# Reworked tail of the last FFN tile: split PSUM evacuation, inline layernorm statistics and fused normalise-plus-residual

A Trainium2 kernel in raw Bass, reviewed for correctness before it was run.

## The reference

~~~python
import numpy as np
import jax
import jax.numpy as jnp
def _softmax(x, axis=-1):
    return jax.nn.softmax(x, axis=axis)
def _gelu(x):
    return jax.nn.gelu(x, approximate=True)
def _silu(x):
    return jax.nn.silu(x)
def _sigmoid(x):
    return jax.nn.sigmoid(x)
def _layernorm(x, axis=-1, eps=1e-05):
    m = jnp.mean(x, axis=axis, keepdims=True)
    v = jnp.var(x, axis=axis, keepdims=True)
    return (x - m) / jnp.sqrt(v + eps)
def _scatter_add(tgt, idx, src, axis=0):
    return tgt.at[idx].add(src)
def _segment_sum(src, seg, n):
    return jax.ops.segment_sum(src, seg, n)
kernel_name = 'mk_sandwich_d1_jaxref_r8_6a41fa'
def setup_inputs(seed: int=0):
    np.random.seed(seed)
    _w = jnp.asarray
    def _L0_attn_setup():
        import jax, jax.numpy as jnp
        import numpy as np
        D_MODEL = 128
        NUM_HEADS = 16
        D_K = D_MODEL // NUM_HEADS
        key = jax.random.key(seed)
        ks = jax.random.split(key, 9)
        B, T = (2, 256)
        s = 1.0 / np.sqrt(D_MODEL)
        return {'x': jax.random.normal(ks[0], (B, T, D_MODEL), dtype=jnp.float32), 'w_q': jax.random.normal(ks[1], (D_MODEL, D_MODEL), dtype=jnp.float32) * s, 'b_q': jnp.zeros((D_MODEL,), dtype=jnp.float32), 'w_k': jax.random.normal(ks[2], (D_MODEL, D_MODEL), dtype=jnp.float32) * s, 'b_k': jnp.zeros((D_MODEL,), dtype=jnp.float32), 'w_v': jax.random.normal(ks[3], (D_MODEL, D_MODEL), dtype=jnp.float32) * s, 'b_v': jnp.zeros((D_MODEL,), dtype=jnp.float32), 'w_o': jax.random.normal(ks[4], (D_MODEL, D_MODEL), dtype=jnp.float32) * s, 'b_o': jnp.zeros((D_MODEL,), dtype=jnp.float32)}
    _L0_attn_in = _L0_attn_setup()
    def _L0_ffn_setup():
        import jax, jax.numpy as jnp
        import numpy as np
        HIDDEN = 128
        MOE_INTER = 64
        SHARED_INTER = 256
        N_EXPERTS = 32
        TOP_K = 6
        N_GROUP = 8
        TOPK_GROUP = 4
        ROUTED_SCALE = 2.5
        def _relu2(x):
            return jnp.square(jax.nn.relu(x))
        def _router(x, gate_w, e_bias):
            T = x.shape[0]
            logits = x.astype(jnp.float32) @ gate_w.astype(jnp.float32).T
            scores = jax.nn.sigmoid(logits)
            sc = scores + e_bias[None, :]
            g = sc.reshape(T, N_GROUP, N_EXPERTS // N_GROUP)
            group_scores = jax.lax.top_k(g, 2)[0].sum(-1)
            group_idx = jax.lax.top_k(group_scores, TOPK_GROUP)[1]
            group_mask = jnp.zeros_like(group_scores).at[jnp.arange(T)[:, None], group_idx].set(1.0)
            score_mask = jnp.repeat(group_mask, N_EXPERTS // N_GROUP, axis=1)
            masked = jnp.where(score_mask > 0, sc, 0.0)
            topk_idx = jax.lax.stop_gradient(jax.lax.top_k(masked, TOP_K)[1])
            topk_w = jnp.take_along_axis(scores, topk_idx, axis=1)
            topk_w = topk_w / (topk_w.sum(-1, keepdims=True) + 1e-20)
            topk_w = topk_w * ROUTED_SCALE
            return (topk_idx, topk_w)
        if __name__ == '__main__':
            out = reference(**setup_inputs())
            print(out.shape, out.dtype)
        key = jax.random.key(seed)
        ks = jax.random.split(key, 6)
        s = 0.02
        return {'hidden_states': jax.random.normal(ks[0], (2, 128, HIDDEN), jnp.float32), 'gate_w': jax.random.normal(ks[1], (N_EXPERTS, HIDDEN), jnp.float32) * s, 'e_bias': jnp.zeros((N_EXPERTS,), jnp.float32), 'up_w': jax.random.normal(ks[2], (N_EXPERTS, MOE_INTER, HIDDEN), jnp.float32) * s, 'down_w': jax.random.normal(ks[3], (N_EXPERTS, HIDDEN, MOE_INTER), jnp.float32) * s, 'shared_up_w': jax.random.normal(ks[4], (SHARED_INTER, HIDDEN), jnp.float32) * s, 'shared_down_w': jax.random.normal(ks[5], (HIDDEN, SHARED_INTER), jnp.float32) * s}
    _L0_ffn_in = _L0_ffn_setup()
    _d = {'L0_attn_x': _L0_attn_in['x'], 'L0_attn_w_q': _L0_attn_in['w_q'], 'L0_attn_b_q': _L0_attn_in['b_q'], 'L0_attn_w_k': _L0_attn_in['w_k'], 'L0_attn_b_k': _L0_attn_in['b_k'], 'L0_attn_w_v': _L0_attn_in['w_v'], 'L0_attn_b_v': _L0_attn_in['b_v'], 'L0_attn_w_o': _L0_attn_in['w_o'], 'L0_attn_b_o': _L0_attn_in['b_o'], 'L0_ffn_gate_w': _L0_ffn_in['gate_w'], 'L0_ffn_e_bias': _L0_ffn_in['e_bias'], 'L0_ffn_up_w': _L0_ffn_in['up_w'], 'L0_ffn_down_w': _L0_ffn_in['down_w'], 'L0_ffn_shared_up_w': _L0_ffn_in['shared_up_w'], 'L0_ffn_shared_down_w': _L0_ffn_in['shared_down_w']}
    _x0 = _d['L0_attn_x']
    _d['L0_attn_x'] = jax.random.normal(jax.random.fold_in(jax.random.key(seed), 1), (16, 256, 128), dtype=_x0.dtype)
    del _x0
    return _d
def reference(L0_attn_x, L0_attn_w_q, L0_attn_b_q, L0_attn_w_k, L0_attn_b_k, L0_attn_w_v, L0_attn_b_v, L0_attn_w_o, L0_attn_b_o, L0_ffn_gate_w, L0_ffn_e_bias, L0_ffn_up_w, L0_ffn_down_w, L0_ffn_shared_up_w, L0_ffn_shared_down_w):
    def _L0_attn_ref(x, w_q, b_q, w_k, b_k, w_v, b_v, w_o, b_o):
        import jax, jax.numpy as jnp
        import numpy as np
        D_MODEL = 128
        NUM_HEADS = 16
        D_K = D_MODEL // NUM_HEADS
        B, T, D = x.shape
        H, dk = (NUM_HEADS, D_K)
        def proj(w, b):
            y = jnp.einsum('btd,ed->bte', x, w) + b
            return y.reshape(B, T, H, dk).transpose(0, 2, 1, 3)
        q = proj(w_q, b_q)
        k = proj(w_k, b_k)
        v = proj(w_v, b_v)
        scores = jnp.einsum('bhtd,bhsd->bhts', q, k) / jnp.sqrt(jnp.float32(dk))
        attn = jax.nn.softmax(scores, axis=-1)
        out = jnp.einsum('bhts,bhsd->bhtd', attn, v)
        out = out.transpose(0, 2, 1, 3).reshape(B, T, D)
        return jnp.einsum('btd,ed->bte', out, w_o) + b_o
    def _L0_ffn_ref(hidden_states, gate_w, e_bias, up_w, down_w, shared_up_w, shared_down_w):
        import jax, jax.numpy as jnp
        import numpy as np
        HIDDEN = 128
        MOE_INTER = 64
        SHARED_INTER = 256
        N_EXPERTS = 32
        TOP_K = 6
        N_GROUP = 8
        TOPK_GROUP = 4
        ROUTED_SCALE = 2.5
        def _relu2(x):
            return jnp.square(jax.nn.relu(x))
        def _router(x, gate_w, e_bias):
            T = x.shape[0]
            logits = x.astype(jnp.float32) @ gate_w.astype(jnp.float32).T
            scores = jax.nn.sigmoid(logits)
            sc = scores + e_bias[None, :]
            g = sc.reshape(T, N_GROUP, N_EXPERTS // N_GROUP)
            group_scores = jax.lax.top_k(g, 2)[0].sum(-1)
            group_idx = jax.lax.top_k(group_scores, TOPK_GROUP)[1]
            group_mask = jnp.zeros_like(group_scores).at[jnp.arange(T)[:, None], group_idx].set(1.0)
            score_mask = jnp.repeat(group_mask, N_EXPERTS // N_GROUP, axis=1)
            masked = jnp.where(score_mask > 0, sc, 0.0)
            topk_idx = jax.lax.stop_gradient(jax.lax.top_k(masked, TOP_K)[1])
            topk_w = jnp.take_along_axis(scores, topk_idx, axis=1)
            topk_w = topk_w / (topk_w.sum(-1, keepdims=True) + 1e-20)
            topk_w = topk_w * ROUTED_SCALE
            return (topk_idx, topk_w)
        if __name__ == '__main__':
            out = reference(**setup_inputs())
            print(out.shape, out.dtype)
        B, S, H = hidden_states.shape
        x = hidden_states.reshape(-1, H)
        T = x.shape[0]
        topk_idx, topk_w = _router(x, gate_w, e_bias)
        combine = jnp.zeros((T, N_EXPERTS), topk_w.dtype).at[jnp.arange(T)[:, None], topk_idx].add(topk_w)
        h = _relu2(jnp.einsum('th,eih->tei', x, up_w))
        h = h * combine[:, :, None]
        moe_out = jnp.einsum('tei,ehi->th', h, down_w)
        shared = _relu2(x @ shared_up_w.T) @ shared_down_w.T
        return (moe_out + shared).reshape(B, S, H)
    x = L0_attn_x
    x = x + _layernorm(_L0_attn_ref(_layernorm(x, axis=-1), L0_attn_w_q, L0_attn_b_q, L0_attn_w_k, L0_attn_b_k, L0_attn_w_v, L0_attn_b_v, L0_attn_w_o, L0_attn_b_o), axis=-1)
    x = x + _layernorm(_L0_ffn_ref(_layernorm(x, axis=-1), L0_ffn_gate_w, L0_ffn_e_bias, L0_ffn_up_w, L0_ffn_down_w, L0_ffn_shared_up_w, L0_ffn_shared_down_w), axis=-1)
    return x
_drawn_inputs = setup_inputs
def setup_inputs(seed=0):
    import zlib
    import numpy as np
    out = dict(_drawn_inputs(seed))
    spreads = {'L0_attn_b_q': (0.0, 0.1),
     'L0_attn_b_k': (0.0, 0.1),
     'L0_attn_b_v': (0.0, 0.1),
     'L0_attn_b_o': (0.0, 0.1),
     'L0_ffn_e_bias': (0.0, 0.1)}
    factors = {}
    for name, (base, spread) in spreads.items():
        noise = np.random.default_rng([zlib.crc32(name.encode()), seed]).standard_normal(out[name].shape)
        drawn = base * np.exp(spread * noise) if base else spread * noise
        out[name] = jnp.asarray(drawn.astype(out[name].dtype))
    for name, factor in factors.items():
        out[name] = (out[name] * factor).astype(out[name].dtype)
    return out
~~~

## The kernel before

This version passed the check below.

Parts that the change does not touch are left out, as marked.

~~~python
from contextlib import ExitStack
import numpy as np
import concourse.bass as bass
from concourse import mybir
F32 = mybir.dt.float32
BF16 = mybir.dt.bfloat16
F32R = mybir.dt.float32r
I32 = mybir.dt.int32
ALU = mybir.AluOpType
ACT = mybir.ActivationFunctionType
AX = mybir.AxisListType
P = 128
NB, T, D = 16, 256, 128
H, DK = 16, 8
TH = T // P
NT = NB * TH
NBLK = H // 2
UB = NBLK // 2
NU = 2 * NB
SLOTS = 6
Q_PARTS = (0, 0, 0, 1, 1, 2)
K_PARTS = (0, 1, 2, 0, 1, 0)
QK_ROWS = SLOTS * DK
M_ROWS = 3
DIFF_ROWS = QK_ROWS + M_ROWS
HALF = P // 2
RING = 6
XSLOT = 2
LEAD = 3
S1_RING, S2_RING = 3, 2
SCALE = float(DK) ** -0.5
KEY_HEADS = (1, 0)
VC = 32
E, EI, GROUPS, TOPG, TOPK = 32, 64, 8, 4, 6
ROUTED_SCALE = 2.5
SI = 256
TILE = 512
NTILE = NB * T // TILE
C4 = TILE // P
RBLK = E * EI // P
SBLK = SI // P
FBLK = RBLK + SBLK
HRING = URING = 4
CGROUP, CRING = 2, 4
NGROUP = RBLK // CGROUP
ROOT_SCALE = ROUTED_SCALE ** 0.5
AHEAD = 4
FIRST = TH * AHEAD
ROUTE_AT = ((3, 4, 5, 6, 7, 8, 9, 11),
            (0, 1, 2, 3, 4, 5, 6, 8))
SPREAD_AT = (13, 11)
NORM_Y_AT = ((3, 4, 5, 6), (1, 3, 4, 5))
NORM_X1_AT = ((12, 13, 14, 15), (11, 12, 13, 14))
ROUTE_FIRST = {(NB - 3, 12): 0, (NB - 3, 14): 1, (NB - 2, 1): 2, (NB - 2, 4): 3, (NB - 2, 8): 4, (NB - 2, 9): 5,
               (NB - 2, 10): 6, (NB - 2, 12): 7}
PREP = (5, 8)
NORM_S = (1, 4, 7, 8)
LAG = 3
HIGH_MASK = -(1 << 12)
CUT = TILE // P
NCUT = -(-FBLK // CUT)
CUT_BATCH = 4
EPS = 1e-5
RSQRT_MAGIC = 0x5F3759DF
ONE_TWICE = float(np.array([0x3F803F80], np.uint32).view(np.float32)[0])
LN_LINKS = 5
RT_LINKS = 16
ABSENT, TAKEN = -3.0e38, 3.0e38
# ... lines 69 to 75 left out
def block_kernel(nc, x, wq, wk, wv, wo, bq, bk, bv, bo, gate, ebias, up, shup, down, shdown,
                 ident_f, ident_b, out):
    with ExitStack() as ctx:
        def sb(name, shape, dt=F32):
            return ctx.enter_context(nc.sbuf_tensor(name, shape, dt))
        def ps(name, shape):
            return ctx.enter_context(nc.psum_tensor(name, shape, F32))
        def sem(name):
            return ctx.enter_context(nc.semaphore(name))
        q_scratch = nc.dram_tensor("q_scratch", (NB, SLOTS, 4, DK, UB, T), BF16).ap()
        k_scratch = nc.dram_tensor("k_scratch", (NB, SLOTS, 4, DK, UB, T), BF16).ap()
        c_scratch = nc.dram_tensor("c_scratch", (NTILE, NGROUP, 2, CGROUP, TILE), F32).ap()
# ... lines 88 to 135 left out
        G_ALL, E_ALL = GROUPS + 8 - TOPG, E + 8 - TOPK
# ... lines 137 to 213 left out
        x2T_done = sem("x2T_done")
        xT_kept = sem("xT_kept")
        xcut_done = sem("xcut_done")
        xhi_done = sem("xhi_done")
        xlo_done = sem("xlo_done")
        logit_done = sem("logit_done")
        e_done = sem("e_done")
        score_done = sem("score_done")
        root_done = sem("root_done")
        wsum_done = sem("wsum_done")
        wroot_done = sem("wroot_done")
        c_done = sem("c_done")
        c_written = sem("c_written")
        c_loaded = [sem(f"c_loaded{i}") for i in range(CRING)]
        cT_done = sem("cT_done")
        cT_kept = sem("cT_kept")
        up_done = sem("up_done")
        rect_done = sem("rect_done")
        sq_done = sem("sq_done")
        down_done = sem("down_done")
        fT_kept = sem("fT_kept")
        f_done = sem("f_done")
        ln4_done = sem("ln4_done")
        fn_done = sem("fn_done")
        fn_last = sem("fn_last")
        ln4_last = sem("ln4_last")
        ot_done = sem("ot_done")
        ot_last = sem("ot_last")
        stored = [sem(f"stored{i}") for i in range(2)]
        N_WQK, N_WA, N_WB = 5, 5, 9
        N_PARTS = 16 * 6
        Y_ALL = NB
        block = ctx.enter_context(nc.Block())
        def x1_bank(i):
            return pX[:, :] if i < 2 else pF[(i - 1) % 2]
        def part3(eng, wait, b):
            wait(part2_done, b + 1)
            eng.tensor_tensor(q_parts[b % 2][:, 2], q_rest[:, :], q_parts[b % 2][:, 1], ALU.subtract)
            eng.tensor_tensor(k_parts[b % 2][:, 2], k_rest[:, :], k_parts[b % 2][:, 1],
                              ALU.subtract).then_inc(part3_done, 1)
        def norm_chain(eng, wait, link, st, work, rs, nm, before_write=None, fused=False):
            v, t, m, d, half = work
            even, odd = st[:, :, 0:3], st[:, :, 3:6]
            eng.tensor_tensor(d, even[:, :, 1], odd[:, :, 1], ALU.subtract)
            eng.tensor_tensor(m, even[:, :, 1], odd[:, :, 1], ALU.add)
            link(eng.tensor_tensor(v, even[:, :, 2], odd[:, :, 2], ALU.add))
            eng.tensor_tensor(d, d, d, ALU.mult)
            eng.tensor_scalar(m, m, -0.5, None, ALU.mult)
            link(eng.tensor_scalar(v, v, 1.0 / D, EPS, ALU.mult, ALU.add))
            link(eng.tensor_scalar(d, d, 0.25, None, ALU.mult))
            link(eng.tensor_tensor(v, v, d, ALU.add))
            if before_write:
                wait(*before_write)
            if not fused:
                link(eng.tensor_tensor(rs, v, power[:, 0:v.shape[-1]], ALU.pow))
                return eng.tensor_tensor(nm, m, rs, ALU.mult)
            eng.tensor_scalar(half, v, -0.5, None, ALU.mult)
            link(eng.tensor_scalar(rs.bitcast(I32), v.bitcast(I32), -0.5, float(RSQRT_MAGIC), ALU.mult, ALU.add))
            for _ in range(3):
                link(eng.tensor_tensor(t, rs, rs, ALU.mult))
                link(eng.tensor_tensor(t, t, half, ALU.mult))
                link(eng.scalar_tensor_tensor(out=rs, in0=t, scalar=1.5, in1=rs, op0=ALU.add, op1=ALU.mult))
            return eng.tensor_tensor(nm, m, rs, ALU.mult)
        @block.sync
        def _(sp):
            xd = x.rearrange("(n p) d -> p n d", p=P)
            sp.dma_start(xbig[:, 0:TH], xd[:, 0:TH]).then_inc(xq_loaded[0], 16)
            sp.dma_start(idf[:, :], ident_f).then_inc(wqk_loaded, 16)
            sp.dma_start(wq_sb[:, :], wq).then_inc(wqk_loaded, 16)
            sp.dma_start(wk_sb[:, :], wk).then_inc(wqk_loaded, 16)
            sp.dma_start(bqk_sb[:, 0:1], bq.unsqueeze(1)).then_inc(wqk_loaded, 16)
            sp.dma_start(bqk_sb[:, 1:2], bk.unsqueeze(1)).then_inc(wqk_loaded, 16)
            sp.dma_start(xbig[:, TH:FIRST], xd[:, TH:FIRST]).then_inc(xq_loaded[1], 16)
            sp.dma_start(wv_sb[:, :], wv).then_inc(wa_loaded, 16)
            sp.dma_start(bv_sb[:, :], bv.unsqueeze(0).to_broadcast((P, D))).then_inc(wa_loaded, 16)
            sp.dma_start(idb[:, :], ident_b).then_inc(wa_loaded, 16)
            sp.dma_start(wo_sb[:, :], wo).then_inc(wa_loaded, 16)
            sp.dma_start(bo_sb[:, :], bo.unsqueeze(0).to_broadcast((P, D))).then_inc(wa_loaded, 16)
            sp.dma_start(xbig[:, FIRST:NT], xd[:, FIRST:NT]).then_inc(xq_loaded[2], 16)
            def write_parts(b):
                sp.wait_ge(part3_done, b + 1)
# ... lines 295 to 356 left out
            def load_c(i, g):
# ... lines 358 to 360 left out
                if n >= CRING:
                    ti, tg = divmod(n - CRING, NGROUP)
                    sp.wait_ge(rect_done, FBLK * ti + SBLK + CGROUP * (tg + 1))
                sp.dma_start(c_ring[n % CRING][:, :, :],
                             c_scratch[i, g].rearrange("r k t -> r (k t)").unsqueeze(0).to_broadcast((EI, 2, CGROUP * TILE))
                             ).then_inc(c_loaded[n % CRING], 16)
            def store(i):
                sp.wait_ge(ot_done, i + 1)
                sp.dma_start(od[:, C4 * i:C4 * (i + 1)], ot[i % 2][:, :, :]).then_inc(stored[i % 2], 16)
            for i in range(NTILE):
                write_c(i)
# ... lines 372 to 376 left out
            for half in range(2):
                sp.wait_ge(ot_last, half + 1)
                c = C4 // 2 * half
                sp.dma_start(od[:, NT - C4 + c:NT - C4 // 2 + c], ot[(NTILE - 1) % 2][:, c:c + C4 // 2]
                             ).then_inc(stored[(NTILE - 1) % 2], 16)
            sp.wait_ge(stored[0], 16 * (NTILE // 2))
            sp.wait_ge(stored[1], 16 * (NTILE // 2 + 1))
        @block.gpsimd
        def _(pool):
            nc.gpsimd.memset(tiny[:, 0:1], 0.0).then_inc(tiny_set, 1)
            for i in range(RING):
                ins = nc.gpsimd.memset(kp[i][:, :, :].rearrange("p a b -> p (a b)").bitcast(F32), ONE_TWICE)
# ... lines 389 to 397 left out
            def split_max(u):
                pool.wait_ge(max_done, 2 * UB * (u + 1))
                if u >= 1:
                    pool.wait_ge(mT_done, u)
                link = Link(pool, mparts_link, 3 * u)
                m, zero = mneg[u % 2], m_zero[:, :, :, :]
# ... lines 404 to 406 left out
                nc.gpsimd.tensor_tensor(m_parts[:, :, :, 2], m_rest[:, :, :, :], m_parts[:, :, :, 1],
                                        ALU.subtract).then_inc(mparts_done, 1)
            def norm(i, link_sem, stats_sem, st, work, rs, nm, used, ready):
                link = Link(pool, link_sem, LN_LINKS * i)
                pool.wait_ge(stats_sem, i + 1)
                norm_chain(nc.gpsimd, pool.wait_ge, link, st[:, :, :],
                           [w[:, :] for w in work], rs[:, :], nm[:, :],
                           (used, i) if i >= 1 else None).then_inc(ready, 1)
                assert link.n == LN_LINKS
            def part2(b):
                pool.wait_ge(rest_done, b + 1)
                nc.gpsimd.tensor_copy(q_parts[b % 2][:, 1], q_rest[:, :])
                nc.gpsimd.tensor_copy(k_parts[b % 2][:, 1], k_rest[:, :]).then_inc(part2_done, 1)
            def norm_x(b):
                pool.wait_ge(ln1_rest_done, 2)
                pool.wait_ge(xnT_done, b)
                for th in range(TH):
                    t = TH * b + th
# ... lines 425 to 433 left out
            def root_of_sum(i):
                pool.wait_ge(wsum_done, i + 1)
                nc.gpsimd.tensor_tensor(w_root[:, :], w_sum[:, :], power[:, 0:C4], ALU.pow).then_inc(wroot_done, 1)
            def residual1(i):
                pool.wait_ge(yn_done, i + 1)
                xi = xbig[:, C4 * i:C4 * (i + 1)]
                nc.gpsimd.tensor_tensor(xi, xi, yn[:, :, :], ALU.add).then_inc(x1_done, 1)
            def residual2(i):
                pool.wait_ge(fn_done, i + 1)
                if i >= 2:
                    pool.wait_ge(stored[i % 2], 16 * (i // 2))
                nc.gpsimd.tensor_tensor(ot[i % 2][:, :, :], xbig[:, C4 * i:C4 * (i + 1)], fn[:, :, :],
                                        ALU.add).then_inc(ot_done, 1)
            def chain_x(n, t0, t1):
                pool.wait_ge(ln1_stats, n + 1)
                norm_chain(nc.gpsimd, pool.wait_ge, Link(pool, ln1_rest_link, LN_LINKS * n), stats[:, t0:t1],
                           [w[:, t0:t1] for w in (nw_v, nw_t, nw_m, nw_d, nw_h)],
                           rs1[:, t0:t1], nm1[:, t0:t1]).then_inc(ln1_rest_done, 1)
            chain_x(0, TH, FIRST)
            for u in range(NU):
                split_max(u)
                if u == 0:
                    part3(nc.gpsimd, pool.wait_ge, 2)
                    chain_x(1, FIRST, NT)
                if u % 2 == 0 and u >= 2:
                    if u // 2 + 2 < NB:
                        part2(u // 2 + 2)
                        part3(nc.gpsimd, pool.wait_ge, u // 2 + 2)
                    if u // 2 + 3 < NB:
                        norm_x(u // 2 + 3)
                for i in range(2):
                    if u == 2 * PREP[i] + 3:
                        chain_y(i)
                    if u == 2 * PREP[i] + 5:
                        residual1(i)
                    if u == 2 * PREP[i] + 7:
                        chain_x1(i)
            root_of_sum(0)
            chain_y(2)
            for i in range(NTILE):
                if i + 2 < NTILE:
                    residual1(i + 2)
                if i + 1 < NTILE:
                    root_of_sum(i + 1)
                if i + 2 < NTILE:
                    chain_x1(i + 2)
                if i >= 1:
                    chain_f(i - 1)
                if i + 3 < NTILE:
                    chain_y(i + 3)
                if i >= 1:
                    residual2(i - 1)
        @block.scalar
        def _(act):
            def normalise(out_, in_, rs, nm):
                return nc.scalar.activation(out_, in_, ACT.Identity, bias=nm, scale=rs)
            def copy(out_, in_):
                return nc.scalar.activation(out_, in_, ACT.Copy)
            def norm_x(b):
                act.wait_ge(*((ln1_done, 1) if b == 0 else (ln1_rest_done, 1 if TH * b < FIRST else 2)))
                if b >= 1:
                    act.wait_ge(xnT_done, b)
                for th in range(TH):
                    t = TH * b + th
                    ins = normalise(xn[:, th], xbig[:, t], rs1[:, t:t + 1], nm1[:, t:t + 1])
                ins.then_inc(xn_done, 1)
            def keep_xnT(b):
                act.wait_ge(xnT_done, b + 1)
                if b >= 3:
                    act.wait_ge(v_done, b - 2)
                copy(xnT[b % 3][:, :], pX[:, 0:T]).then_inc(xnT_kept, 1)
            def part1_q(b):
                act.wait_ge(qk_done, b + 1)
                if b >= 2:
                    act.wait_ge(scratch_done[b % 2], N_PARTS * (b // 2))
                nc.scalar.activation(q_parts[b % 2][:, 0], pX[:, 0:T], ACT.Identity, bias=bqk_sb[:, 0:1])
            def part1_k(b):
# ... lines 511 to 515 left out
            def part2(b):
                assert b < AHEAD
                act.wait_ge(rest_done, b + 1)
                copy(q_parts[b % 2][:, 1], q_rest[:, :])
                copy(k_parts[b % 2][:, 1], k_rest[:, :]).then_inc(part2_done, 1)
            def keep_mT(u):
                act.wait_ge(mT_done, u + 1)
                if u >= 2:
                    act.wait_ge(m_packed[(u - 2) % RING], 2 * 16 * ((u - 2) // RING + 1))
                copy(mT_sb[u % 2][:, :], pXb[0:2 * M_ROWS * UB, 0:T]).then_inc(mT_kept, 1)
            def exp(b, s):
                j, hh = s // 2, KEY_HEADS[s % 2]
# ... lines 528 to 531 left out
                nc.scalar.activation(probs[j][:, hh], pS2[n % S2_RING][:, :, :], ACT.Exp,
                                     scale=SCALE).then_inc(exp_done, 1)
            def keep_oT(b, half):
                act.wait_ge(pv_done, 4 * b + 2 * half + 2)
                if b >= 1:
                    act.wait_ge(o_done, TH * b)
                copy(oT_sb[:, 2 * half:2 * half + 2, :], pO[:, :, :]).then_inc(oT_kept, 1)
            def keep_onT(b):
                act.wait_ge(onT_done, b + 1)
                if b >= 1:
                    act.wait_ge(y_done, b)
                copy(onT[:, :], pY[:, 0:T]).then_inc(onT_kept, 1)
            def norm_y(i, c):
                if c == 0:
# ... lines 546 to 559 left out
            def keep_xT(i):
                act.wait_ge(x2T_done, i + 1)
                if i >= 1:
                    act.wait_ge(logit_done, i)
                    act.wait_ge(xlo_done, i)
                copy(xT[:, :], x1_bank(i)).then_inc(xT_kept, 1)
            def high_x(i):
                act.wait_ge(xcut_done, i + 1)
                if i >= 2:
                    act.wait_ge(up_done, FBLK * (i - 1))
                copy(x_hi[i % 2], x_cut[:, :]).then_inc(xhi_done, 1)
            def high_up(c):
                act.wait_ge(wcut_done, c + 1)
                blocks = slice(CUT * c, min(CUT * (c + 1), FBLK))
                copy(up_hi[:, blocks].rearrange("p a b -> p (a b)"),
                     w_cut[:, 0:P * (blocks.stop - blocks.start)]).then_inc(whi_done, 1)
            def exp_logits(i):
# ... lines 577 to 580 left out
            def keep_cT(i):
                act.wait_ge(cT_done, i + 1)
                if i >= 1:
                    act.wait_ge(c_written, 16 * i)
                copy(cT[:, :], pX[0:E, 0:TILE]).then_inc(cT_kept, 1)
            def root_score(i):
                act.wait_ge(score_done, i + 1)
                nc.scalar.activation(root[:, :, :], score[:, :, :], ACT.Sqrt).then_inc(root_done, 1)
            def square(n):
                act.wait_ge(rect_done, n + 1)
                if n == 0:
                    act.wait_ge(wlo_done, NCUT)
                if n >= HRING:
                    act.wait_ge(down_done, n - HRING + 1)
                nc.scalar.activation(h_sb[n % HRING], r_sb[n % URING][:, :], ACT.Square).then_inc(sq_done, 1)
            def keep_fT(i):
                act.wait_ge(down_done, FBLK * (i + 1))
                if i >= 1:
                    act.wait_ge(f_done, i)
                copy(fT_sb[:, :], pF[i % 2]).then_inc(fT_kept, 1)
            def norm_f(i, c):
                if c == 0:
                    act.wait_ge(ln4_done, i + 1)
                    if i >= 1:
                        act.wait_ge(ot_done, i)
                ins = normalise(fn[:, c], pN[:, D * c:D * (c + 1)], rs4[:, c:c + 1], nm4[:, c:c + 1])
                if i == NTILE - 1:
                    ins.then_inc(fn_last, 1)
                elif c == C4 - 1:
                    ins.then_inc(fn_done, 1)
            act.wait_ge(tiny_set, 1)
            nc.scalar.activation(tiny[:, 1:2], tiny[:, 0:1], ACT.Exp)
            act.wait_ge(wqk_loaded, 16 * N_WQK)
            act.wait_ge(xq_loaded[0], 16)
            for b in range(AHEAD):
                if b == 1:
                    act.wait_ge(xq_loaded[1], 16)
                if b == AHEAD - 1:
                    keep_mT(0)
                norm_x(b)
                keep_xnT(b)
                part1(b)
                if b + 1 < AHEAD:
                    part2(b)
            keep_mT(1)
            act.wait_ge(xq_loaded[2], 16)
            for b in range(NB):
                proj = b + AHEAD < NB
                last = b == NB - 1
                for s in range(H):
                    exp(b, s)
                    if s == 3 and b >= 1:
                        keep_oT(b - 1, 1)
# ... lines 634 to 665 left out
            for i in range(NTILE):
                for k in range(FBLK):
                    square(FBLK * i + k)
                    if i == 0:
                        if k == 0:
                            keep_oT(NB - 1, 1)
                        if k == 7:
                            keep_onT(NB - 1)
                    if i == 0 and k == 1:
                        keep_xT(1)
                    if i + 1 < NTILE:
                        if k == (2 if i == 0 else 0):
                            exp_logits(i + 1)
                        if k == (5 if i == 0 else 3):
                            root_score(i + 1)
                        if k == 15:
                            high_x(i + 1)
                        if k == SPREAD_AT[i >= 1]:
                            keep_cT(i + 1)
                    if i + 2 < NTILE:
                        if k in NORM_Y_AT[i >= 1]:
                            norm_y(i + 2, NORM_Y_AT[i >= 1].index(k))
                        if k in NORM_X1_AT[i >= 1]:
                            norm_x1(i + 2, NORM_X1_AT[i >= 1].index(k))
                        if k == 17 - (i >= 1):
                            keep_xT(i + 2)
                    if i >= 1:
                        if k == 2:
                            keep_fT(i - 1)
                        if 14 <= k < 14 + C4:
                            norm_f(i - 1, k - 14)
            keep_fT(NTILE - 1)
            for c in range(C4):
                norm_f(NTILE - 1, c)
        @block.vector
        def _(dve):
            def rest(b):
                dve.wait_ge(part1_done, b + 1)
                if b >= 1:
                    dve.wait_ge(part3_done, b)
                for i, (left, parts) in enumerate(((q_rest, q_parts[b % 2]), (k_rest, k_parts[b % 2]))):
                    ins = nc.vector.scalar_tensor_tensor(out=left[:, :], in0=pX[:, T * i:T * (i + 1)],
                                                         scalar=bqk_sb[:, i:i + 1], in1=parts[:, 0],
                                                         op0=ALU.add, op1=ALU.subtract)
                ins.then_inc(rest_done, 1)
            def keep_v(b):
                dve.wait_ge(v_done, b + 1)
                if b >= 2:
                    dve.wait_ge(pv_done, 4 * (b - 1))
                nc.vector.tensor_tensor(vv[b % 2][:, :, :, 0:DK],
                                        pY[:, 0:T].rearrange("p (a h d) -> p a h d", a=TH, h=H),
                                        bv_sb[:, :].rearrange("p (h d) -> p h d", h=H).unsqueeze(1)
                                        .to_broadcast((P, TH, H, DK)),
                                        ALU.add).then_inc(v_kept, 1)
            def row_max(u, k, hh):
                if k == 0 and hh == 0 and u >= 2:
                    dve.wait_ge(mparts_done, u - 1)
                n = 2 * (UB * u + k) + hh
                dve.wait_ge(s1_done, n + 1)
                nc.vector.tensor_reduce(mneg[u % 2][:, :, hh, k], pS1[n % S1_RING][:, :].rearrange("p (a s) -> p a s", a=TH),
                                        AX.X, ALU.max, negate=True).then_inc(max_done, 1)
            def norm_o(b, th):
                dve.wait_ge(o_done, TH * b + th + 1)
# ... lines 729 to 733 left out
                nc.vector.tensor_tensor(o_sb[:, th].rearrange("p (h d) -> p h d", h=H), o[:, :, 0:DK],
                                        o_rec[:, th].unsqueeze(2).to_broadcast((P, H, DK)),
                                        ALU.mult).then_inc(o_kept, 1)
            def keep_y(b):
                dve.wait_ge(y_done, b + 1)
                nc.vector.tensor_tensor(ybig[:, TH * b:TH * (b + 1)],
                                        pY[:, 0:T].rearrange("p (a e) -> p a e", a=TH),
                                        bo_sb[:, :].unsqueeze(1).to_broadcast((P, TH, D)),
                                        ALU.add).then_inc(y_kept, 1)
            def stats_y(i):
                dve.wait_ge(y_kept, 2 * (i + 1))
# ... lines 745 to 756 left out
            def stats_f(i):
                dve.wait_ge(f_done, i + 1)
                if i >= 1:
                    dve.wait_ge(ln4_done, i)
                for c in range(C4):
                    ins = nc.vector.bn_stats(stats4[:, c, :], pN[:, D * c:D * (c + 1)])
# ... lines 763 to 771 left out
            def route(link, i, step):
# ... lines 773 to 806 left out
                if step == 6:
                    link(nc.vector.tensor_reduce(w_sum[:, :], comb[:, :, :], AX.X, ALU.add))
                    nc.vector.tensor_scalar(w_sum[:, :], w_sum[:, :], 1e-20, None, ALU.add).then_inc(wsum_done, 1)
                if step == 7:
                    dve.wait_ge(wroot_done, i + 1)
                    nc.vector.scalar_tensor_tensor(out=root_c[:, :, :], in0=root_c[:, :, :], scalar=ROOT_SCALE,
                                                   in1=w_root[:, :].unsqueeze(2).to_broadcast((P, C4, E)),
                                                   op0=ALU.mult, op1=ALU.mult).then_inc(c_done, 1)
                    assert link.n == RT_LINKS, link.n
            def cut_x(i):
# ... lines 817 to 825 left out
                if i >= 2:
                    dve.wait_ge(up_done, FBLK * (i - 1))
                nc.vector.tensor_tensor(x_lo[i % 2], xT[:, :], x_cut[:, :], ALU.subtract).then_inc(xlo_done, 1)
            def cut_up(c):
                if c == 0:
# ... lines 831 to 839 left out
                nc.vector.tensor_tensor(up_lo[:, blocks].rearrange("p a b -> p (a b)"), up_in[c], bits,
                                        ALU.subtract).then_inc(wlo_done, 1)
            def rect(i, k):
                n = FBLK * i + k
# ... lines 844 to 855 left out
                nc.vector.scalar_tensor_tensor(out=r_sb[n % URING][:, :], in0=pU[n % URING], scalar=0.0,
                                               in1=c_ring[group % CRING][:, at], op0=ALU.max,
                                               op1=ALU.mult).then_inc(rect_done, 1)
            link = Link(dve, ln1_link, 0)
            dve.wait_ge(xq_loaded[0], 16)
            for t in range(TH):
                ins = nc.vector.bn_stats(stats[:, t, :], xbig[:, t])
            link(ins)
            norm_chain(nc.vector, dve.wait_ge, link, stats[:, 0:TH],
                       [w[:, 0:TH] for w in (nw_v, nw_t, nw_m, nw_d, nw_h)],
                       rs1[:, 0:TH], nm1[:, 0:TH], fused=True).then_inc(ln1_done, 1)
            dve.wait_ge(xq_loaded[1], 16)
            for t in range(TH, FIRST):
# ... lines 869 to 914 left out
                    if (b, s) in ROUTE_FIRST:
                        route(rt, 0, ROUTE_FIRST[b, s])
            for i in range(NTILE):
                rt = Link(dve, rt_link, RT_LINKS * (i + 1))
                for k in range(FBLK):
                    rect(i, k)
                    if i == 0:
                        if k in (4, 5):
                            norm_o(NB - 1, k - 4)
                        if k == 10:
                            keep_y(NB - 1)
                    if i + 1 < NTILE and k in ROUTE_AT[i >= 1]:
                        route(rt, i + 1, ROUTE_AT[i >= 1].index(k))
                    if i + 1 < NTILE and k == 14:
                        cut_x(i + 1)
                    if i == 0 and k == 0:
                        stats_y(2)
                    if i + 3 < NTILE and k == 15:
                        stats_y(i + 3)
                    if i + 2 < NTILE:
                        if k == 7:
                            stats_x1(i + 2)
                    if i >= 1 and k == 10:
                        stats_f(i - 1)
            stats_f(NTILE - 1)
            dve.wait_ge(f_stats, NTILE)
            norm_chain(nc.vector, dve.wait_ge, Link(dve, ln4_last, 0), stats4[:, :, :], [w[:, :] for w in work4],
                       rs4[:, :], nm4[:, :], (fn_done, NTILE - 1), fused=True).then_inc(ln4_done, 1)
            for half in range(2):
                dve.wait_ge(fn_last, C4 // 2 * (half + 1))
                if half == 0:
                    dve.wait_ge(stored[(NTILE - 1) % 2], 16 * (NTILE // 2 - 1))
                cs = slice(C4 // 2 * half, C4 // 2 * (half + 1))
                nc.vector.tensor_tensor(ot[(NTILE - 1) % 2][:, cs], fn[:, cs],
                                        xbig[:, NT - C4 + cs.start:NT - C4 + cs.stop], ALU.add).then_inc(ot_last, 1)
        @block.tensor
        def _(pe):
            mm, tr = nc.tensor.matmul, nc.tensor.transpose
            def transpose_x(b):
                pe.wait_ge(xn_done, b + 1)
                for th in range(TH):
                    ins = tr(pX[:, P * th:P * (th + 1)], xn[:, th], idf[:, :])
                ins.then_inc(xnT_done, 1)
            def project_q(b):
                pe.wait_ge(xnT_kept, b + 1)
                mm(pX[:, 0:T], wq_sb[:, :], xnT[b % 3][:, :], start=True, stop=True)
            def project_k(b):
                mm(pX[:, T:2 * T], wk_sb[:, :], xnT[b % 3][:, :], start=True, stop=True).then_inc(qk_done, 1)
            def project_v(b):
                pe.wait_ge(xnT_kept, b + 1)
                for th in range(TH):
                    ins = mm(pY[:, D * th:D * (th + 1)], xnT[b % 3][:, P * th:P * (th + 1)], wv_sb[:, :],
                             start=True, stop=True)
                ins.then_inc(v_done, 1)
            def query_scores(u, k, hh, th):
                slot, n = u % RING, 2 * (UB * u + k) + hh
                rows = slice(HALF * hh, HALF * hh + QK_ROWS)
                return mm(pS1[n % S1_RING][:, T * th:T * (th + 1)], qp[slot][rows, k, P * th:P * (th + 1)],
                          kp[slot][rows, k, :], start=True, stop=True)
            def key_scores(u, k, i, sh):
                slot, n = u % RING, 2 * (UB * u + k) + i
                rows = slice(HALF * KEY_HEADS[i], HALF * KEY_HEADS[i] + DIFF_ROWS)
                return mm(pS2[n % S2_RING][:, sh], kp[slot][rows, k, P * sh:P * (sh + 1)], qp[slot][rows, k, :],
                          start=True, stop=True)
            def query_scores_free(u, k, hh):
                n = 2 * (UB * u + k) + hh
# ... lines 981 to 1062 left out
            def up_block(i, k):
                n = FBLK * i + k
                block = k + RBLK if k < SBLK else k - SBLK
                bank = pU[n % URING]
# ... lines 1067 to 1070 left out
                    pe.wait_ge(xlo_done, i + 1)
                if n == 0:
                    pe.wait_ge(whi_done, NCUT)
                    pe.wait_ge(wlo_done, NCUT)
                mm(bank, up_hi[:, block], x_hi[i % 2], start=True, stop=False)
                mm(bank, up_hi[:, block], x_lo[i % 2], start=False, stop=False)
                mm(bank, up_lo[:, block], x_hi[i % 2], start=False, stop=True).then_inc(up_done, 1)
            def down_block(n):
                i, k = divmod(n, FBLK)
                block = k + RBLK if k < SBLK else k - SBLK
                pe.wait_ge(sq_done, n + 1)
                if k == 0 and i >= 2:
                    pe.wait_ge(fT_kept, i - 1)
                if k == 0 and 1 <= i < NTILE - 1:
                    pe.wait_ge(xT_kept, i + 2)
                if k == 0 and i == 1:
                    pe.wait_ge(y_kept, NB)
                mm(pF[i % 2], down_sb[:, block], h_sb[n % HRING], start=k == 0,
                   stop=k == FBLK - 1).then_inc(down_done, 1)
            def transpose_f(i):
                pe.wait_ge(fT_kept, i + 1)
                if i >= 1:
                    pe.wait_ge(fn_done, i)
                for c in range(C4):
                    ins = tr(pN[:, P * c:P * (c + 1)], fT_sb[:, P * c:P * (c + 1)], idf[:, :])
                ins.then_inc(f_done, 1)
            pe.wait_ge(wqk_loaded, 16 * N_WQK)
            def project(b):
                if b >= 1:
                    pe.wait_ge(rest_done, b)
                transpose_x(b)
                project_q(b)
                project_k(b)
            for b in range(AHEAD - 1):
                project(b)
                if b == 0:
                    pe.wait_ge(wa_loaded, 16 * N_WA)
                    project_v(0)
            for u in range(LEAD):
                for k in range(UB):
                    scores_by_query(u, k)
                    if u == 1 and k == 1:
                        pe.wait_ge(rest_done, AHEAD - 1)
                        transpose_max(0)
                    if u == 1 and k == 2:
                        pe.wait_ge(mT_kept, 1)
                        project(AHEAD - 1)
                    if u == 2 and k == 1:
                        pe.wait_ge(rest_done, AHEAD)
# ... lines 1120 to 1193 left out
            for i in range(NTILE):
                for k in range(FBLK):
# ... lines 1196 to 1216 left out
                    if i + 1 < NTILE:
# ... lines 1218 to 1224 left out
                        if k == 17 - (i >= 1) and i + 2 < NTILE:
                            pe.wait_ge(*((fT_kept, i) if i >= 1 else (y_kept, NB)))
                            transpose_x1(i + 2)
            for n in range(FBLK * NTILE - LAG, FBLK * NTILE):
                down_block(n)
            transpose_f(NTILE - 1)
def kernel(**inputs):
# ... lines 1232 to 1260 left out
    for name in names:
        v = np.ascontiguousarray(arrays[name])
        maps[f"in_{name}"] = v
        args.append(nc.dram_tensor(f"in_{name}", v.shape, mybir.dt.from_np(v.dtype), kind="ExternalInput").ap())
    args.append(nc.dram_tensor("out_x", (NB * T, D), F32, kind="ExternalOutput").ap())
# ... lines 1266 to 1269 left out
~~~

## The change

The change shortens the serial tail after the last down-projection. ScalarE and VectorE each evacuate half of the last transposed FFN result, and TensorE starts transposing the first half while the second is still being copied. VectorE then computes the variance inline and GpSimd takes the inverse root with `pow`, while VectorE subtracts the mean straight from PSUM. One `scalar_tensor_tensor` per chunk scales, adds the residual and feeds the two half-stores.

~~~diff
--- before.py
+++ after.py
@@ -234,9 +234,10 @@
         fT_kept = sem("fT_kept")
         f_done = sem("f_done")
         ln4_done = sem("ln4_done")
         fn_done = sem("fn_done")
-        fn_last = sem("fn_last")
+        f_half = sem("f_half")
+        var4_done, root4_done = sem("var4_done"), sem("root4_done")
         ln4_last = sem("ln4_last")
         ot_done = sem("ot_done")
         ot_last = sem("ot_last")
         stored = [sem(f"stored{i}") for i in range(2)]
@@ -482,8 +483,10 @@
                 if i + 3 < NTILE:
                     chain_y(i + 3)
                 if i >= 1:
                     residual2(i - 1)
+            pool.wait_ge(var4_done, 1)
+            nc.gpsimd.tensor_tensor(rs4[:, :], work4[0][:, :], power[:, 0:C4], ALU.pow).then_inc(root4_done, 1)
         @block.scalar
         def _(act):
             def normalise(out_, in_, rs, nm):
                 return nc.scalar.activation(out_, in_, ACT.Identity, bias=nm, scale=rs)
@@ -603,11 +606,9 @@
                     act.wait_ge(ln4_done, i + 1)
                     if i >= 1:
                         act.wait_ge(ot_done, i)
                 ins = normalise(fn[:, c], pN[:, D * c:D * (c + 1)], rs4[:, c:c + 1], nm4[:, c:c + 1])
-                if i == NTILE - 1:
-                    ins.then_inc(fn_last, 1)
-                elif c == C4 - 1:
+                if c == C4 - 1:
                     ins.then_inc(fn_done, 1)
             act.wait_ge(tiny_set, 1)
             nc.scalar.activation(tiny[:, 1:2], tiny[:, 0:1], ACT.Exp)
             act.wait_ge(wqk_loaded, 16 * N_WQK)
@@ -693,11 +694,11 @@
                         if k == 2:
                             keep_fT(i - 1)
                         if 14 <= k < 14 + C4:
                             norm_f(i - 1, k - 14)
-            keep_fT(NTILE - 1)
-            for c in range(C4):
-                norm_f(NTILE - 1, c)
+            act.wait_ge(down_done, FBLK * NTILE)
+            act.wait_ge(f_done, NTILE - 1)
+            copy(fT_sb[:, 0:TILE // 2], pF[(NTILE - 1) % 2][:, 0:TILE // 2]).then_inc(fT_kept, 1)
         @block.vector
         def _(dve):
             def rest(b):
                 dve.wait_ge(part1_done, b + 1)
@@ -935,19 +936,34 @@
                         if k == 7:
                             stats_x1(i + 2)
                     if i >= 1 and k == 10:
                         stats_f(i - 1)
+            dve.wait_ge(down_done, FBLK * NTILE)
+            dve.wait_ge(f_done, NTILE - 1)
+            nc.vector.tensor_copy(fT_sb[:, TILE // 2:], pF[(NTILE - 1) % 2][:, TILE // 2:]).then_inc(f_half, 1)
             stats_f(NTILE - 1)
             dve.wait_ge(f_stats, NTILE)
-            norm_chain(nc.vector, dve.wait_ge, Link(dve, ln4_last, 0), stats4[:, :, :], [w[:, :] for w in work4],
-                       rs4[:, :], nm4[:, :], (fn_done, NTILE - 1), fused=True).then_inc(ln4_done, 1)
-            for half in range(2):
-                dve.wait_ge(fn_last, C4 // 2 * (half + 1))
-                if half == 0:
-                    dve.wait_ge(stored[(NTILE - 1) % 2], 16 * (NTILE // 2 - 1))
-                cs = slice(C4 // 2 * half, C4 // 2 * (half + 1))
-                nc.vector.tensor_tensor(ot[(NTILE - 1) % 2][:, cs], fn[:, cs],
-                                        xbig[:, NT - C4 + cs.start:NT - C4 + cs.stop], ALU.add).then_inc(ot_last, 1)
+            v, t, m, d, half = [w[:, :] for w in work4]
+            even, odd = stats4[:, :, 0:3], stats4[:, :, 3:6]
+            link = Link(dve, ln4_last, 0)
+            nc.vector.tensor_tensor(d, even[:, :, 1], odd[:, :, 1], ALU.subtract)
+            nc.vector.tensor_tensor(m, even[:, :, 1], odd[:, :, 1], ALU.add)
+            link(nc.vector.tensor_tensor(v, even[:, :, 2], odd[:, :, 2], ALU.add))
+            nc.vector.tensor_scalar(v, v, 1.0 / D, EPS, ALU.mult, ALU.add)
+            link(nc.vector.scalar_tensor_tensor(out=d, in0=d, scalar=0.25, in1=d, op0=ALU.mult, op1=ALU.mult))
+            nc.vector.tensor_tensor(v, v, d, ALU.add).then_inc(var4_done, 1)
+            dve.wait_ge(fn_done, NTILE - 1)
+            dve.wait_ge(ot_done, NTILE - 1)
+            link(nc.vector.scalar_tensor_tensor(out=fn[:, :, :], in0=m.unsqueeze(2).to_broadcast((P, C4, D)), scalar=-0.5,
+                                                in1=pN[:, :].rearrange("p (c d) -> p c d", c=C4),
+                                                op0=ALU.mult, op1=ALU.add))
+            dve.wait_ge(stored[(NTILE - 1) % 2], 16 * (NTILE // 2 - 1))
+            dve.wait_ge(root4_done, 1)
+            for c in range(C4):
+                ins = nc.vector.scalar_tensor_tensor(out=ot[(NTILE - 1) % 2][:, c], in0=fn[:, c], scalar=rs4[:, c:c + 1],
+                                                     in1=xbig[:, NT - C4 + c], op0=ALU.mult, op1=ALU.add)
+                if c % 2:
+                    ins.then_inc(ot_last, 1)
         @block.tensor
         def _(pe):
             mm, tr = nc.tensor.matmul, nc.tensor.transpose
             def transpose_x(b):
@@ -1091,8 +1107,10 @@
                 pe.wait_ge(fT_kept, i + 1)
                 if i >= 1:
                     pe.wait_ge(fn_done, i)
                 for c in range(C4):
+                    if i == NTILE - 1 and c == C4 // 2:
+                        pe.wait_ge(f_half, 1)
                     ins = tr(pN[:, P * c:P * (c + 1)], fT_sb[:, P * c:P * (c + 1)], idf[:, :])
                 ins.then_inc(f_done, 1)
             pe.wait_ge(wqk_loaded, 16 * N_WQK)
             def project(b):
~~~

## The check

The check is the build for the chip, then a run in the instruction-level simulator with its race detector on. The run must end, and the outputs must be finite and agree with the reference within bounds. The ways it can end:

A. it passes
B. a data race: two accesses to the same memory (SBUF, PSUM or DRAM) that nothing orders, a PSUM bank conflict among them
C. a semaphore race: a wait that different increments can meet, or an increment or clear that is not ordered with a wait and can change what the wait sees
D. deadlock or hang: instructions wait on each other for ever, whether the build finds the cycle, the simulator stops, or the run times out
E. NaN or inf turns up in an output or on the way
F. wrong values: finite, but they differ from the reference by more than the check allows
G. a read of memory that was never written or still holds another tile's data, or an access out of bounds
H. the build refuses the kernel: no space, an operand or instruction that the hardware rules do not allow, or a check of the builder such as low-precision accumulation
I. the chip stops the program with an error

## The review, before the run

Sizes: NTILE = 8, FBLK = 18, TILE = 512, C4 = 4. The last tile uses `pF[1]`, `ot[1]` and `stored[1]`.

**`pF[1]`, the least trusted place.** ScalarE runs `copy(fT_sb[:, 0:TILE // 2], pF[(NTILE - 1) % 2][:, 0:TILE // 2])`. VectorE runs `tensor_copy(fT_sb[:, TILE // 2:], pF[(NTILE - 1) % 2][:, TILE // 2:])`.
- Both wait for the same two events: `down_done` at 144 and `f_done` at 7. Neither waits for the other. `f_half` and `fT_kept` go only to TensorE.
- The accumulator is 512 fp32 columns, which is 2 KiB, exactly one bank. Columns 0–255 and 256–511 are therefore the same bank on the same 128 partitions.
- The last `down_done` increment releases both engines together, so the two reads overlap in practice.
- The Trainium skill's page "PSUM — Partial Sum Buffer" counts ScalarE-read against VectorE-read on one bank and quadrant as a collision, even at disjoint columns.
- The old code had one reader here, `keep_fT(NTILE - 1)`. Elsewhere the shown code hands a bank from one engine to the next by semaphore, as `rest` does with `part1_done` on `pX`.
- The open point is whether the race detector applies the bank rule to two reads. If it only looks for a write in the pair, this passes.

**`fT_sb`.** The two halves are disjoint. `f_done` at 7 means `transpose_f(0..6)` has read the old contents. `fT_kept` reaches 7 + 1 = 8 for chunks 0 and 1, and `f_half` guards chunks 2 and 3. Safe.

**`pN`.** Writes wait for `fn_done` at 7. VectorE reads only after `f_done` reaches 8, in `stats_f(7)`, and is then the only user. Safe.

**`work4`, `stats4`.** GpSimd's `chain_f(6)` used them. `stats_f(7)` waits for `ln4_done` at 7 before VectorE overwrites them. Safe.

**`rs4`.** GpSimd's new `pow` follows `residual2(6)`, which waited for `fn_done` at 7, so ScalarE's reads in `norm_f(6)` are over. `var4_done` orders `v` into the `pow`, and `root4_done` orders the result back. Safe.

**`fn`.** It is overwritten after `fn_done` at 7 (ScalarE's write) and `ot_done` at 7 (GpSimd's read in `residual2(6)`). The third `link` covers its reuse by the final four instructions. Safe.

**`ot[1]`.** Stores 1, 3 and 5 give 48, and the wait is 16 * 3 = 48. `ot_last` rises after c = 1 and c = 3, matching the two half-stores. The final `stored[1]` wait of 80 is 48 + 32. Safe.

**VectorE chain.** `d`, `m` and `v` are complete at the first `link`. The scaled `v` and squared `d` are complete at the second, before the add. Safe.

**Counts.** `ln4_done` now ends at 7 and no shown code waits for 8. `fn_last` loses both its producers and its consumer. `ot_done` stays at 7.

**Deadlock.** The order is `transpose_f(6)`, the last `down_block`, the copies, `transpose_f(7)`, the statistics, `pow`, then the final writes. No wait points backwards.

**Numerics.** The variance is (M2e + M2o)/D + EPS + 0.25(me − mo)², as in `norm_chain`. `m` times −0.5 is minus the mean, so the result is (f − mean)·rs + x. The `pow` is the form GpSimd already uses for earlier tiles.

**Operands.** The mean subtraction has one PSUM input and one broadcast SBUF input. Its shapes agree at [128, 4, 128], and nothing unwritten is read. Two extra semaphores are unlikely to exhaust the pool.

Chances: A 35%, B 57%, C 1%, D 1%, E 1%, F 1%, G 1%, H 2%, I 1%.

Forecast: B

## The result

The version failed with a data race.

~~~text
PsumBankConflict: PSUM bank conflict (core 0): DVE READ(pY) and the earlier Activation READ(pY) both use PSUM bank 7, partitions 0-31, and nothing orders them: the earlier instruction is Activation instruction #688 and engine DVE is only synchronized with Activation instructions through #686. Two engines may not access one 2048-byte PSUM bank within the same 32-partition quadrant at the same time, reads included and whether or not their bytes overlap (here partitions 0-127 on Activation and 0-127 on DVE): the bank is one single-ported RAM per partition and the hardware does not arbitrate. On trn2 the NEFF runs to completion and NRT reports TRAINIUM_NC_ERROR_TYPE_PSUM_COLLISION (NRT_EXEC_COMPLETED_WITH_ERR, code 1004), a colliding read can return corrupted data and a colliding Activation or DVE write is mostly dropped; measured for every pairing of a PE write, an Activation read or write and a DVE read or write in one block, clean across quadrants and across banks. Order the two with a semaphore wait, or put them on different banks. (neuron-cc's scheduler fences such pairs, in a pass concourse does not run; Tile serializes the accesses to each PSUM bank.)
Prior Instruction I-3381 : ACT Activation wait:S[f_done]>=7 out=[dt.float32@fT_sb_set:[[512, 128], [1, 256]]] in=[dt.float32@pY_set:[[512, 128], [1, 256]], 0, 1, 0] func=ActivationFunctionType.Copy  update:S[fT_kept]++1
Current Instruction I-5458 : DVE TensorCopy wait:S[f_done]>=7 out=[dt.float32@fT_sb_set+256:[[512, 128], [1, 256]]] in=[dt.float32@pY_set+256:[[512, 128], [1, 256]]]  update:S[f_half]++1
~~~

## The repair

A later version passed the same check. Against the failing version:

~~~diff
--- before.py
+++ after.py
@@ -229,19 +229,18 @@
         cT_kept = sem("cT_kept")
         up_done = sem("up_done")
         rect_done = sem("rect_done")
         sq_done = sem("sq_done")
         down_done = sem("down_done")
         fT_kept = sem("fT_kept")
         f_done = sem("f_done")
         ln4_done = sem("ln4_done")
         fn_done = sem("fn_done")
-        f_half = sem("f_half")
         var4_done, root4_done = sem("var4_done"), sem("root4_done")
         ln4_last = sem("ln4_last")
         ot_done = sem("ot_done")
         ot_last = sem("ot_last")
         stored = [sem(f"stored{i}") for i in range(2)]
         N_WQK, N_WA, N_WB = 5, 5, 9
         N_PARTS = 16 * 6
         Y_ALL = NB
         block = ctx.enter_context(nc.Block())
@@ -689,21 +688,19 @@
                         if k in NORM_X1_AT[i >= 1]:
                             norm_x1(i + 2, NORM_X1_AT[i >= 1].index(k))
                         if k == 17 - (i >= 1):
                             keep_xT(i + 2)
                     if i >= 1:
                         if k == 2:
                             keep_fT(i - 1)
                         if 14 <= k < 14 + C4:
                             norm_f(i - 1, k - 14)
-            act.wait_ge(down_done, FBLK * NTILE)
-            act.wait_ge(f_done, NTILE - 1)
-            copy(fT_sb[:, 0:TILE // 2], pF[(NTILE - 1) % 2][:, 0:TILE // 2]).then_inc(fT_kept, 1)
+            keep_fT(NTILE - 1)
         @block.vector
         def _(dve):
             def rest(b):
                 dve.wait_ge(part1_done, b + 1)
                 if b >= 1:
                     dve.wait_ge(part3_done, b)
                 for i, (left, parts) in enumerate(((q_rest, q_parts[b % 2]), (k_rest, k_parts[b % 2]))):
                     ins = nc.vector.scalar_tensor_tensor(out=left[:, :], in0=pX[:, T * i:T * (i + 1)],
                                                          scalar=bqk_sb[:, i:i + 1], in1=parts[:, 0],
@@ -931,21 +928,18 @@
                     if i == 0 and k == 0:
                         stats_y(2)
                     if i + 3 < NTILE and k == 15:
                         stats_y(i + 3)
                     if i + 2 < NTILE:
                         if k == 7:
                             stats_x1(i + 2)
                     if i >= 1 and k == 10:
                         stats_f(i - 1)
-            dve.wait_ge(down_done, FBLK * NTILE)
-            dve.wait_ge(f_done, NTILE - 1)
-            nc.vector.tensor_copy(fT_sb[:, TILE // 2:], pF[(NTILE - 1) % 2][:, TILE // 2:]).then_inc(f_half, 1)
             stats_f(NTILE - 1)
             dve.wait_ge(f_stats, NTILE)
             v, t, m, d, half = [w[:, :] for w in work4]
             even, odd = stats4[:, :, 0:3], stats4[:, :, 3:6]
             link = Link(dve, ln4_last, 0)
             nc.vector.tensor_tensor(d, even[:, :, 1], odd[:, :, 1], ALU.subtract)
             nc.vector.tensor_tensor(m, even[:, :, 1], odd[:, :, 1], ALU.add)
             link(nc.vector.tensor_tensor(v, even[:, :, 2], odd[:, :, 2], ALU.add))
             nc.vector.tensor_scalar(v, v, 1.0 / D, EPS, ALU.mult, ALU.add)
@@ -1102,20 +1096,18 @@
                 if k == 0 and i == 1:
                     pe.wait_ge(y_kept, NB)
                 mm(pF[i % 2], down_sb[:, block], h_sb[n % HRING], start=k == 0,
                    stop=k == FBLK - 1).then_inc(down_done, 1)
             def transpose_f(i):
                 pe.wait_ge(fT_kept, i + 1)
                 if i >= 1:
                     pe.wait_ge(fn_done, i)
                 for c in range(C4):
-                    if i == NTILE - 1 and c == C4 // 2:
-                        pe.wait_ge(f_half, 1)
                     ins = tr(pN[:, P * c:P * (c + 1)], fT_sb[:, P * c:P * (c + 1)], idf[:, :])
                 ins.then_inc(f_done, 1)
             pe.wait_ge(wqk_loaded, 16 * N_WQK)
             def project(b):
                 if b >= 1:
                     pe.wait_ge(rest_done, b)
                 transpose_x(b)
                 project_q(b)
                 project_k(b)
~~~

## Which parts matter

Each of these was run through the same check:

- only the part of the repair at lines 698 to 700 (from `act.wait_ge(down_done, FBLK * NTILE)`) of the failing version: failed with a data race, as before
- only the part of the repair at lines 940 to 942 (from `dve.wait_ge(down_done, FBLK * NTILE)`) of the failing version: deadlocked ("DeadlockException: Deadlock detected! / simulate(): machine quiescent with 10 timeline(s) still parked — deadlock: /   core 0 I-1544: parked on SemWait { wait: SyncWait { sync_type: semaphore, id: 198, ant_name: Some("var4_done"), wait_mode: sem_ge_imm, wait_value: Some(1), wait_reg: None }, receive_overhead_ns: 35 }")
- only the part of the repair at lines 1111 to 1112 (from `if i == NTILE - 1 and c == C4 // 2:`) of the failing version: failed with a data race, as before
- the repair without its part at lines 238 to 238 (from `f_half = sem("f_half")`) of the failing version: passed the check
- the repair without its part at lines 698 to 700 (from `act.wait_ge(down_done, FBLK * NTILE)`) of the failing version: gave wrong values ("output 0 (16, 256, 128): relative error 1.723e-01 (under 2e-2 is asked for); farthest at (15, 70, 0): 0.2643280029296875 for 5.341462135314941")

## Why

**The fault.** Two engines read one PSUM bank with nothing ordering them. ScalarE runs `copy(fT_sb[:, 0:TILE // 2], pF[(NTILE - 1) % 2][:, 0:TILE // 2])`. VectorE runs `nc.vector.tensor_copy(fT_sb[:, TILE // 2:], pF[(NTILE - 1) % 2][:, TILE // 2:])`.

With `TILE = 512` fp32 columns, `pF[1]` is 2048 bytes, which is one whole bank. Splitting it by column leaves both halves in the same bank on the same 128 partitions. The tool names the tensor `pY`, bank 7, with the second read at `pY_set+256`.

**How the message arises.**
- Both instructions wait for `down_done` at `FBLK * NTILE` = 144 and for `f_done` at `NTILE - 1` = 7. Those waits order each read after TensorE's last accumulation.
- They do not order the reads with each other. `down_done` carries ScalarE's progress only as far as the last `square`, through `sq_done`. The ScalarE copy comes later in that engine's code.
- The copies signal `fT_kept` and `f_half`. In the code shown only TensorE waits on these two semaphores, and only `transpose_f` waits for the values that these copies give.
- This agrees with the report. The ScalarE read is Activation instruction #688, and DVE is "only synchronized with Activation instructions through #686".

**What removes it.** Three parts of the repair work together.
- Lines 940 to 942 delete the VectorE copy, so the second reader is gone. Alone this deadlocked, because nothing then increments `f_half`. TensorE stops at `pe.wait_ge(f_half, 1)`, before the `f_done` increment that ends `transpose_f(7)`. VectorE stops in `stats_f(7)` at `f_done` 8, before its `var4_done` increment. GpSimd stops at `pool.wait_ge(var4_done, 1)`, which is the parked wait quoted.
- Lines 1111 to 1112 delete that TensorE wait. Alone this still failed with the race, since both reads remain.
- Lines 698 to 700 put back `keep_fT(NTILE - 1)`, which copies all 512 columns. Alone this still raced with the VectorE copy. The repair without it gave wrong values, because columns 256–511 of `fT_sb` were never refreshed for the last tile and still held the previous tile's result. The farthest error, at (15, 70, 0), is token 3910. The last tile starts at token 3584, so this is column 326, in the half that was not copied.

Deleting the declaration `f_half = sem("f_half")` is tidying, as the repair passed without it.

**Cure or silence.** It is a cure. One engine reads the bank after `down_done`, and VectorE's next step waits for `f_done` 8, which follows `fT_kept` 8. The inline variance, the GpSimd `pow` and the fused residual all stay in the passing version, so they were not at fault.

**Not settled.** No run shows what the lost split costs in time. Keeping the split and making VectorE wait for `fT_kept` at `NTILE` before its copy should also order the two reads (not run), but the two copies would then run one after the other.

## On a chip

It can do harm on a chip: the Trainium skill's page "PSUM — Partial Sum Buffer" reports that a ScalarE read overlapping a VectorE read in one bank and quadrant raises `PSUM_COLLISION`, even at disjoint columns, and that the colliding reads mostly return wrong data while the run completes with status 1004. Whether these two copies would overlap in a given execution depends on timing that nothing shown measures.

## The review in hindsight

The review was right. The deciding step was to turn the column split into bytes: "The accumulator is 512 fp32 columns, which is 2 KiB, exactly one bank." It also checked that both copies wait for the same two events and that `f_half` and `fT_kept` go only to TensorE.

The point it left open, whether the detector applies the bank rule to two reads, is settled by the tool's words "reads included and whether or not their bytes overlap".

One sentence claims more than the code gives: the last `down_done` increment "releases both engines together, so the two reads overlap in practice". ScalarE still has the last `norm_f(6, c)` after its last `square` and before its copy, so simultaneous arrival is not shown. The forecast did not need it, since the missing order alone is what the tool reports.

Of the items it marked safe, `rs4`, `fn`, `ot[1]` and the VectorE chain remain in the version that passed.

## What to carry to other kernels

When a PSUM evacuation is split between ScalarE and VectorE, work out the bank and quadrant of each half, because disjoint columns of one 2 KiB bank in the same quadrant still conflict when nothing orders the accesses, even for two reads. Two engines released by the same semaphore are ordered after the producer but not, by that wait, with each other, so look for a wait from one to the other or give them different banks. When undoing such a split, remove the copy and the wait on its semaphore, and widen the remaining copy, in one step: the partial repairs run here that left any of these out raced, deadlocked or left stale data in half of the buffer.
